# A change to a kernel

A Trainium2 kernel in raw Bass. Each change is traced through the code before it is run; then its result is given, and at the end why.

## The inputs

From the reference program:

~~~python
kernel_name = 'mk_seq_preln_d1_jaxref_r4_1cfabf'
_drawn_inputs = setup_inputs
def setup_inputs(seed: int=0):
    np.random.seed(seed)
    _w = jnp.asarray
    def _L0_attn_setup():
        import jax, jax.numpy as jnp
        import numpy as np
        import math
        DIM_EMB = 256
        DIM_QK = 256
        DIM_V = 256
        NORM_FACT = 1.0 / math.sqrt(DIM_EMB)
        key = jax.random.key(seed)
        k0, k1, k2, k3 = jax.random.split(key, 4)
        x = jax.random.normal(k0, (4, 1024, DIM_EMB), dtype=jnp.float32)
        s = 1.0 / math.sqrt(DIM_EMB)
        Wq = jax.random.uniform(k1, (DIM_QK, DIM_EMB), jnp.float32, -s, s)
        Wk = jax.random.uniform(k2, (DIM_QK, DIM_EMB), jnp.float32, -s, s)
        Wv = jax.random.uniform(k3, (DIM_V, DIM_EMB), jnp.float32, -s, s)
        return {'x': x, 'Wq': Wq, 'Wk': Wk, 'Wv': Wv}
    _L0_attn_in = _L0_attn_setup()
    def _L0_ffn_setup():
        import jax, jax.numpy as jnp
        import numpy as np
        B, S, D = (2, 512, 256)
        E, K, F = (16, 2, 128)
        FS = 256
        key = jax.random.key(seed)
        ks = jax.random.split(key, 8)
        def w(k, shape, fan_in):
            return jax.random.normal(k, shape, jnp.float32) / np.sqrt(fan_in).astype(np.float32)
        return {'x': jax.random.normal(ks[0], (B, S, D), jnp.float32), 'Wr': w(ks[1], (D, E), D), 'Wg': w(ks[2], (E, D, F), D), 'Wu': w(ks[3], (E, D, F), D), 'Wd': w(ks[4], (E, F, D), F), 'Sg': w(ks[5], (D, FS), D), 'Su': w(ks[6], (D, FS), D), 'Sd': w(ks[7], (FS, D), FS)}
    _L0_ffn_in = _L0_ffn_setup()
    _d = {'L0_attn_x': _L0_attn_in['x'], 'L0_attn_Wq': _L0_attn_in['Wq'], 'L0_attn_Wk': _L0_attn_in['Wk'], 'L0_attn_Wv': _L0_attn_in['Wv'], 'L0_ffn_Wr': _L0_ffn_in['Wr'], 'L0_ffn_Wg': _L0_ffn_in['Wg'], 'L0_ffn_Wu': _L0_ffn_in['Wu'], 'L0_ffn_Wd': _L0_ffn_in['Wd'], 'L0_ffn_Sg': _L0_ffn_in['Sg'], 'L0_ffn_Su': _L0_ffn_in['Su'], 'L0_ffn_Sd': _L0_ffn_in['Sd']}
    _x0 = _d['L0_attn_x']
    _d['L0_attn_x'] = jax.random.normal(jax.random.fold_in(jax.random.key(seed), 1), (8, 512, 256), dtype=_x0.dtype)
    del _x0
    return _d
def setup_inputs(seed=0):
    import zlib
    import numpy as np
    out = dict(_drawn_inputs(seed))
    spreads = {}
    factors = {}
    for name, (base, spread) in spreads.items():
        noise = np.random.default_rng([zlib.crc32(name.encode()), seed]).standard_normal(out[name].shape)
        drawn = base * np.exp(spread * noise) if base else spread * noise
        out[name] = jnp.asarray(drawn.astype(out[name].dtype))
    for name, factor in factors.items():
        out[name] = (out[name] * factor).astype(out[name].dtype)
    return out
~~~

## The kernel

This version passes the check below. Parts that the changes do not touch are left out, as marked.

~~~python
from contextlib import ExitStack
import concourse.bass as bass
from concourse import mybir
from concourse.alu_op_type import AluOpType as ALU
F32, F32R, BF16 = mybir.dt.float32, mybir.dt.float32r, mybir.dt.bfloat16
I32, U32 = mybir.dt.int32, mybir.dt.uint32
ACT = mybir.ActivationFunctionType
AX = mybir.AxisListType.X
P = 128
EPS = 1e-5
def block_kernel(nc, x_in, wq_in, wk_in, wv_in, wr_in, wg_in, wu_in, wd_in, sg_in, su_in, sd_in, out):
    B, N, D = x_in.shape
    E, _, F = wg_in.shape
    FS = sg_in.shape[1]
    NT = N // P
    DK = D // P
    FK = FS // P
    K = 2
    T = B * N
# ... lines 20 to 22 left out
    EARLY = 3
    XW = D + 4
    PAD_ROW = E * REGION
    WROW = 3 * D
# ... lines 27 to 29 left out
    x1_dram = nc.dram_tensor("x1_dram", [B, P, NT * D], F32, kind="Internal").ap()
    xn2_dram = nc.dram_tensor("xn2_dram", [B, P, NT * D], F32, kind="Internal").ap()
# ... lines 32 to 35 left out
    we_hi_dram = nc.dram_tensor("we_hi_dram", [P, E * WROW], F32, kind="Internal").ap()
    with ExitStack() as ctx:
# ... lines 38 to 41 left out
        ATTN_BYTES = 100 * 1024 + 256
        LATE_BYTES = 48 * 1024
        attn_start = -(-nc.sbuf_base // 32) * 32
        attn_area = sb("attn_area", [P, ATTN_BYTES // 4])
        late_start = -(-nc.sbuf_base // 32) * 32
        late_area = sb("late_area", [P, LATE_BYTES // 4])
        places = {}
        def place(area, key, name, shape, dt=F32):
            size = 4
            for n in shape[1:]:
                size *= n
            at = places.get(key, 0)
            places[key] = at + size
            assert at + size <= (ATTN_BYTES if area is attn_area else LATE_BYTES), name
            return nc.alloc_sbuf_tensor_at(name, shape, dt, offset=(attn_start if area is attn_area else late_start) + at)
        x = place(attn_area, "A", "x", [P, B, NT, D])
        xn = place(attn_area, "A", "xn", [P, NT, D])
# ... lines 59 to 68 stand in the diff
        wqk_lo = place(attn_area, "A", "wqk_lo", [P, DK, D], F32R)
        places["A"] += 256
        places["setup"] = places["A"]
        prob = place(attn_area, "A", "prob", [P, NT, N])
        pT_hi = place(attn_area, "A", "pT_hi", [P, NT, N], F32R)
        pT_lo = place(attn_area, "A", "pT_lo", [P, NT, N], F32R)
        wvT_hi = place(attn_area, "A", "wvT_hi", [P, DK, D], F32R)
        wvT_lo = place(attn_area, "A", "wvT_lo", [P, DK, D], F32R)
        wq = place(attn_area, "setup", "wq", [P, DK, D])
        wk = place(attn_area, "setup", "wk", [P, DK, D])
        wv = place(attn_area, "setup", "wv", [P, DK, D])
        wq_hi = place(attn_area, "setup", "wq_hi", [P, DK, D], F32R)
        wq_lo = place(attn_area, "setup", "wq_lo", [P, DK, D], F32R)
        wk_hi = place(attn_area, "setup", "wk_hi", [P, DK, D], F32R)
        wk_lo = place(attn_area, "setup", "wk_lo", [P, DK, D], F32R)
        sgu = place(attn_area, "setup", "sgu", [P, DK, 2 * FS])
        sd = place(attn_area, "setup", "sd", [P, FK, D])
        we_hi = place(attn_area, "C", "we_hi", [P, E * WROW], F32R)
        we_raw = place(late_area, "raw", "we_raw", [P, E * WROW])
        we_lo = place(late_area, "lo", "we_lo", [P, E * WROW], F32R)
        def also(tensor_key, name, shape, dt=F32):
            return place(attn_area, tensor_key, name, shape, dt)
        cx = [also("late rows", f"cx{i}", [P, 4, XW]) for i in range(2)]
        places["dxT"] = places["late rows"]
        cxT_hi = also("late rows", "cxT_hi", [P, 4 * DK, P], F32R)
        cxT_lo = also("late rows", "cxT_lo", [P, 4 * DK, P], F32R)
        dxT_hi = also("dxT", "dxT_hi", [P, DK, N], F32R)
        dxT_lo = also("dxT", "dxT_lo", [P, DK, N], F32R)
        places["hidden"] = places["late rows"]
        csilu = also("hidden", "csilu", [P, 4, F])
        ch = also("hidden", "ch", [P, 4, F])
        chT_hi = also("hidden", "chT_hi", [P, 4, P], F32R)
        chT_lo = also("hidden", "chT_lo", [P, 4, P], F32R)
        dh = also("late rows", "dh", [P, FK, N])
        dh_hi = also("late rows", "dh_hi", [P, FK, N], F32R)
        dh_lo = also("late rows", "dh_lo", [P, FK, N], F32R)
        cy = [also("late rows", f"cy{i}", [P, 4, D]) for i in range(2)]
        y = [place(attn_area, "D", "y0", [P, B, NT, D]), place(late_area, "D late", "y1", [P, B, NT, D])]
        places["D"] = 48 * 1024
        res_parts = [place(attn_area, "D", "res_early", [P, B // 2, NT, D]),
                     place(late_area, "D late", "res_late", [P, B // 2, NT, D])]
        res = [res_parts[b // (B // 2)][:, b % (B // 2), :, :] for b in range(B)]
        xn2 = [sb(f"xn2_{i}", [P, NT, XW]) for i in range(2)]
        we_hi_part = sb("we_hi_part", [P, 2 * WROW], F32R)
        sgu_hi, sgu_lo = sb("sgu_hi", [P, DK, 2 * FS], F32R), sb("sgu_lo", [P, DK, 2 * FS], F32R)
        sd_hi, sd_lo = sb("sd_hi", [P, FK, D], F32R), sb("sd_lo", [P, FK, D], F32R)
        wr = sb("wr", [P, DK, E])
        wr_hi, wr_lo = sb("wr_hi", [P, DK, E], F32R), sb("wr_lo", [P, DK, E], F32R)
        ident = sb("ident", [P, P])
        before = sb("before", [P, P], BF16)
# ... lines 119 to 136 left out
        logitT = sb("logitT", [E, N])
# ... lines 138 to 165 left out
        bank = [ctx.enter_context(nc.psum_tensor(f"bank{i}", [P, 512], F32)) for i in range(8)]
        names = """x0_in x1_in x_in w_in wv_in wr_in s_in raw_in
            consts pool_step
            wqk_raw_hi wqk_raw_lo wqk_done wvT_done wqk_h wqk_l wr_h wr_l s_h s_l
            bn0 bn1 mv0 mv1 pm0 pm1 ln0 ln1 xn_ready xn2_ready t1 t2 xh xl x2h x2l
            q_done qh ql v_done vh vl s_done mx e_done pt ptH ptL ps16 pscale o_done x1_done
            x1_out xn2_out0 xn2_out1
            logitsT_done logitT_read logits_done logit_read rt_top rt_pick rt_hot rt_over rt_exp rt_sum
            rank_done rank_read rt_row rt_rowpick rt_slot rt_best row_end
            token_cp token_next scattered0 scattered1 zero_fill
# ... lines 176 to 183 stand in the diff
        block = ctx.enter_context(nc.Block())
        def batches(eng, step):
            for i in range(2):
                step(i, i)
            with eng.Fori(0, (B - 4) // 2) as u:
                for par in range(2):
                    step(2 * u + (2 + par), par)
            for i in range(B - 2, B):
# ... lines 192 to 194 left out
        def below(i, n):
            return not isinstance(i, int) or i < n
        def quads(eng, step, body=2):
            for q in range(3):
                step(q, q % 4, first=(q == 0))
# ... lines 200 to 203 left out
        def rows_of(b):
            return [cx[0], cx[1], cx[0], xn2[0], xn2[1], cx[0], cx[1], xn2[0]][b]
        def of_tiles(engine, row, q):
            return nc.values_load_multi_w_load_instructions(
                tile_map[0:1, row, bass.ds(4 * q, 4)], engines=[engine], min_val=0,
                max_val=PAD_ROW if row == 0 else (E - 1) * WROW,
# ... lines 210 to 217 left out
        def _(sp):
# ... lines 219 to 223 left out
            sp.dma_start(x[:, 1, :, :].rearrange("p j d -> p (j d)"), x_v[1]).then_inc(S["x1_in"], 16)
            sp.dma_start(sgu[:, :, 0:FS], sg_in.rearrange("(k p) f -> p k f", p=P)).then_inc(S["s_in"], 16)
            sp.dma_start(sgu[:, :, FS:2 * FS], su_in.rearrange("(k p) f -> p k f", p=P)).then_inc(S["s_in"], 16)
            sp.dma_start(sd[:, :, :], sd_in.rearrange("(k p) e -> p k e", p=P)).then_inc(S["s_in"], 16)
            for b in range(2, B):
                sp.dma_start(x[:, b, :, :].rearrange("p j d -> p (j d)"), x_v[b]).then_inc(S["x_in"], 16)
            for e in range(E):
                w = we_raw[:, e * WROW:e * WROW + 2 * D].rearrange("p (k c f) -> p k c f", k=DK, c=2)
# ... lines 232 to 287 stand in the diff
                pad_tails(sp, mybir.EngineType.SP, 4 * u)
            sp.wait_ge(S["map_ready"], 2)
            sp.wait_ge(S["zero_fill"], 16 * (E + 1))
            sp.wait_ge(S["scattered0"], 16 * K * NT * B // 2)
            sp.wait_ge(S["scattered1"], 16 * K * NT * B // 2)
            sp.wait_ge(S["dt"], DK * EARLY)
            def load_quad(q, par):
                if at_least(q, 2):
                    sp.wait_ge(S["cgate"], q - 1)
                rows = of_tiles(mybir.EngineType.SP, 0, q)
                for s in range(4):
# ... lines 299 to 314 stand in the diff
                load_quad(2 * u + 5, 1)
                load_quad(2 * u + 6, 0)
            load_quad(QUADS - 1, 1)
            sp.wait_ge(S["ct"], 2 * QUADS)
            sp.wait_ge(S["cgate"], QUADS)
            load_rows(EARLY + 2)
            load_rows(EARLY + 3)
            sp.wait_ge(S["cdn"], 2 * QUADS)
            for b in range(B // 2, B):
                load_residual(b)
            sp.wait_ge(S["dt"], DK * (EARLY + 1))
            load_rows(EARLY + 4)
            def load_y(b):
                if b >= 4:
                    sp.wait_ge(S["y_summed"], b - 3)
                for k, rows in enumerate([y_second, y_best]):
                    sp.dma_start(y[k][:, b, :, :].rearrange("p j d -> p (j d)"), rows[b]).then_inc(S[f"y_in{b % 4}"], 16)
            def store_final(b):
                sp.wait_ge(S["y_added"], b + 1)
                if b >= EARLY:
                    sp.wait_ge(S["dsum"], b + 1)
                sp.dma_start(out_v[b], res[b].rearrange("p j d -> p (j d)")).then_inc(S["out_done"], 16)
# ... lines 337 to 344 left out
            sp.wait_ge(S["out_done"], 16 * B)
        @block.gpsimd
        def _(pool):
# ... lines 348 to 374 left out
            def scale_shift(i, k):
# ... lines 376 to 379 left out
                if not isinstance(i, int) or i >= 1:
                    pool.wait_ge(S["xn_ready" if k == 0 else "xn2_ready"], i)
# ... lines 382 to 385 left out
            def scatter(i, par):
# ... lines 387 to 391 left out
                g.tensor_scalar(token_no[:, :], token_no[:, :], float(N), None, ALU.add).then_inc(S["token_next"], 1)
# ... lines 393 to 396 left out
            def step(i, par):
                if at_least(i, 2):
                    scatter(i - 2, par)
                if below(i, B - 2):
# ... lines 401 to 404 left out
                cols = bass.ds(i * (2 * WROW), 2 * WROW)
                g.tensor_tensor(we_lo[:, cols], we_raw[:, cols], we_hi_part[:, :].bitcast(F32), ALU.subtract)\
# ... lines 407 to 413 left out
            def scatter_outputs(q, m, first=False, last=False):
                hold("cyr", 4 * q + 4)
                for s in range(4):
                    g.indirect_dma_start(y_by_token, bass.IndirectOffsetOnAxis(ap=dest[m][:, s:s + 1], axis=0),
                                         cy[m % 2][:, s, :], None, bounds_check=2 * T - 1,
                                         oob_is_err=False).then_inc(S[f"c_out{m % 2}"], 16)
            quads(pool, scatter_outputs, 4)
            for b in range(B):
                pool.wait_ge(S[f"y_in{b % 4}"], 32 * (b // 4 + 1))
                rows = [y[k][:, b, :, :].rearrange("p j d -> p (j d)") for k in range(K)]
                g.tensor_tensor(rows[0], rows[0], rows[1], ALU.add).then_inc(S["y_summed"], 1)
        @block.scalar
        def _(act):
            a = nc.scalar
            def hi(dst, src, done):
                return a.activation(dst, src, ACT.Copy).then_inc(S[done], 1)
            def normalise(i, k, par=0):
# ... lines 431 to 435 left out
                else:
                    dst, done = xn2[par], "xn2_ready"
# ... lines 438 to 445 left out
            def xT(i):
                for k in range(DK):
                    act.wait_ge(S["t1"], DK * i + k + 1)
                    hi(xT_hi[:, k, :], bank[k][:, :], "xh")
            def x2T(i):
                for k in range(DK):
                    act.wait_ge(S["t2"], DK * i + k + 1)
                    hi(x2T_hi[:, k, :], bank[6 + k][:, :], "x2h")
            def q(i):
                for m in range(DK):
                    act.wait_ge(S["q_done"], DK * i + m + 1)
                    hi(q_hi[:, m, :], bank[4 + m][:, :], "qh")
            def v(i):
                for m in range(2):
                    act.wait_ge(S["v_done"], 2 * i + m + 1)
                    hi(v_hi[:, 2 * m:2 * m + 2, :].rearrange("p j d -> p (j d)"), bank[2 + m][:, :], "vh")
            def exps(i, rows):
                for n in rows:
# ... lines 464 to 466 left out
            def pT(i, blocks):
                for m in blocks:
                    act.wait_ge(S["pt"], NT * i + m + 1)
                    hi(pT_hi[:, m, :], bank[(2 + m) % NT][:, :], "ptH")
            def logitsT(i):
                act.wait_ge(S["logitsT_done"], i + 1)
# ... lines 473 to 477 left out
            hi(wq_hi[:, :, :], wq[:, :, :], "wqk_raw_hi")
            hi(wk_hi[:, :, :], wk[:, :, :], "wqk_raw_hi")
            act.wait_ge(S["wr_in"], 16)
            hi(wr_hi[:, :, :], wr[:, :, :], "wr_h")
            normalise(0, 0)
            act.wait_ge(S["wqk_done"], 1)
            hi(wqk_hi[:, :, :].rearrange("p k d -> p (k d)"), bank[4][:, :], "wqk_h")
            act.wait_ge(S["wvT_done"], 1)
            hi(wvT_hi[:, :, :].rearrange("p k d -> p (k d)"), bank[5][:, :], "wqk_h")
            xT(0)
            act.wait_ge(S["s_in"], 48)
            hi(sgu_hi[:, :, :], sgu[:, :, :], "s_h")
            hi(sd_hi[:, :, :], sd[:, :, :], "s_h")
# ... lines 491 to 493 left out
            def step(i, par):
                exps(i, range(NT))
                if below(i, B - 1):
# ... lines 497 to 501 left out
                if below(i, B - 1):
# ... lines 503 to 505 left out
                if not below(i, B - 1):
                    d_x(0)
                if isinstance(i, int) and i == 0:
                    act.wait_ge(S["raw_in"], 16 * 3 * E)
                if at_least(i, 1):
                    act.wait_ge(S["we_hi_out"], 16 * i)
                    act.wait_ge(S["we_l"], i)
                hi(we_hi_part[:, :], we_raw[:, bass.ds(i * (2 * WROW), 2 * WROW)], "we_h")
                if at_least(i, 1):
                    gate_exp(i - 1)
                if below(i, B - 2):
                    normalise(i + 2, 0)
                if below(i, B - 1):
                    v(i + 1)
                else:
                    d_silu(0, 0)
                normalise(i, 1, par)
            def d_x(b):
                for k in range(DK):
                    act.wait_ge(S["dt"], DK * b + k + 1)
                    hi(dxT_hi[:, k, :], bank[k][:, :], "dxh")
            def d_silu(b, f):
                act.wait_ge(S["dgu"], FK * b + f + 1)
                if b >= 1:
                    act.wait_ge(S["dhl"], FK * b)
                a.activation(dh[:, f, :], bank[2 + 2 * f][:, :], ACT.Silu).then_inc(S["dsi"], 1)
            def d_h(b):
                if b >= 1:
                    act.wait_ge(S["ddn"], 2 * b)
                for f in range(FK):
                    act.wait_ge(S["dhm"], FK * b + f + 1)
                    hi(dh_hi[:, f, :], dh[:, f, :], "dhh")
            batches(act, step)
            d_silu(0, 1)
            x2T(B - 1)
            d_h(0)
            d_x(1)
# ... lines 543 to 553 stand in the diff
            def c_x(q):
                for h in range(2):
                    act.wait_ge(S["ct"], 2 * q + h + 1)
                    hi(cxT_hi[:, 4 * h:4 * h + 4, :].rearrange("p k t -> p (k t)"), bank[h][:, :], "cxh")
            def c_silu(q):
                for h in range(2):
                    act.wait_ge(S["cgu"], 2 * q + h + 1)
                    a.activation(csilu[:, 2 * h:2 * h + 2, :],
                                 bank[2 + h][:, :].rearrange("p (s c f) -> p s c f", s=2, c=2)[:, :, 0, :],
                                 ACT.Silu).then_inc(S["cs"], 1)
            def c_h(q):
                act.wait_ge(S["cth"], q + 1)
                hi(chT_hi[:, :, :].rearrange("p s t -> p (s t)"), bank[4][:, :], "chh")
            def c_y(q, m):
# ... lines 568 to 570 left out
                for s in range(4):
                    if s % 2 == 0:
                        act.wait_ge(S["cdn"], 2 * q + s // 2 + 1)
                    a.activation(cy[m % 2][:, s, :], bank[6 + s // 2][:, s % 2 * D:(s % 2 + 1) * D], ACT.Copy,
                                 scale=gate[m][:, s:s + 1]).then_inc(S["cyr"], 1)
            def c_step(q, m, first=False, last=False):
                c_silu(q)
                if not last:
                    c_x(q + 1)
                if not first:
# ... lines 581 to 588 stand in the diff
            for b in range(EARLY, B):
                d_silu(b, 0)
                d_silu(b, 1)
                if b + 1 < B:
                    d_x(b + 1)
                d_h(b)
        @block.vector
        def _(dve):
# ... lines 597 to 600 left out
            def lo(dst, src, hi_half, done):
                return v_.tensor_tensor(dst, src, hi_half.bitcast(F32), ALU.subtract).then_inc(S[done], 1)
# ... lines 603 to 620 left out
            def maxes(i, rows):
                for n in rows:
                    dve.wait_ge(S["s_done"], NT * i + n + 1)
                    v_.tensor_reduce(neg_max[:, n:n + 1], bank[n][:, :], AX, ALU.max, negate=True)\
                        .then_inc(S["mx"], 1)
            def xT(i):
                for k in range(DK):
                    dve.wait_ge(S["xh"], DK * i + k + 1)
                    lo(xT_lo[:, k, :], bank[k][:, :], xT_hi[:, k, :], "xl")
            def x2T(i):
                for k in range(DK):
                    dve.wait_ge(S["x2h"], DK * i + k + 1)
                    lo(x2T_lo[:, k, :], bank[6 + k][:, :], x2T_hi[:, k, :], "x2l")
            def q(i):
                for m in range(DK):
                    dve.wait_ge(S["qh"], DK * i + m + 1)
                    lo(q_lo[:, m, :], bank[4 + m][:, :], q_hi[:, m, :], "ql")
            def v(i):
                for m in range(2):
                    dve.wait_ge(S["vh"], 2 * i + m + 1)
                    lo(v_lo[:, 2 * m:2 * m + 2, :].rearrange("p j d -> p (j d)"), bank[2 + m][:, :],
                       v_hi[:, 2 * m:2 * m + 2, :].rearrange("p j d -> p (j d)"), "vl")
            def pT(i, blocks):
                for m in blocks:
                    dve.wait_ge(S["ptH"], NT * i + m + 1)
                    lo(pT_lo[:, m, :], bank[(2 + m) % NT][:, :], pT_hi[:, m, :], "ptL")
# ... lines 647 to 683 left out
            def route_b(i, par, at=5):
# ... lines 685 to 700 left out
                with nc.allow_low_precision(reason="whole numbers below 2**24"):
# ... lines 702 to 708 left out
            lo(wq_lo[:, :, :], wq[:, :, :], wq_hi[:, :, :], "wqk_raw_lo")
            dve.wait_ge(S["wqk_raw_hi"], 2)
            lo(wk_lo[:, :, :], wk[:, :, :], wk_hi[:, :, :], "wqk_raw_lo")
            dve.wait_ge(S["wr_h"], 1)
            lo(wr_lo[:, :, :], wr[:, :, :], wr_hi[:, :, :], "wr_l")
            stats(1, 0)
            dve.wait_ge(S["wqk_h"], 1)
            lo(wqk_lo[:, :, :].rearrange("p k d -> p (k d)"), bank[4][:, :],
               wqk_hi[:, :, :].rearrange("p k d -> p (k d)"), "wqk_l")
            dve.wait_ge(S["wqk_h"], 2)
            lo(wvT_lo[:, :, :].rearrange("p k d -> p (k d)"), bank[5][:, :],
# ... lines 720 to 722 left out
            lo(sgu_lo[:, :, :], sgu[:, :, :], sgu_hi[:, :, :], "s_l")
            dve.wait_ge(S["s_h"], 2)
            lo(sd_lo[:, :, :], sd[:, :, :], sd_hi[:, :, :], "s_l")
            q(0)
            v(0)
            def step(i, par):
# ... lines 729 to 731 left out
                if below(i, B - 1):
# ... lines 733 to 737 left out
                if below(i, B - 1):
                    q(i + 1)
                else:
                    d_x(0)
                if below(i, B - 2):
                    stats(i + 2, 0)
                if at_least(i, 1):
                    route_a(i - 1)
                residual(i)
                stats(i, 1)
                if below(i, B - 1):
                    v(i + 1)
            def d_x(b):
                for k in range(DK):
                    dve.wait_ge(S["dxh"], DK * b + k + 1)
                    lo(dxT_lo[:, k, :], bank[k][:, :], dxT_hi[:, k, :], "dxl")
            def d_mul(b, f):
                dve.wait_ge(S["dsi"], FK * b + f + 1)
                v_.tensor_tensor(dh[:, f, :], dh[:, f, :], bank[3 + 2 * f][:, :], ALU.mult).then_inc(S["dhm"], 1)
            def d_h(b):
                for f in range(FK):
                    dve.wait_ge(S["dhh"], FK * b + f + 1)
                    lo(dh_lo[:, f, :], dh[:, f, :], dh_hi[:, f, :], "dhl")
            def add_shared(b, to):
                for m in range(2):
                    dve.wait_ge(S["ddn"], 2 * b + m + 1)
                    rows = to[:, 2 * m:2 * m + 2, :].rearrange("p j d -> p (j d)")
# ... lines 765 to 772 stand in the diff
            d_mul(0, 1)
            x2T(B - 1)
            d_h(0)
            d_x(1)
            route_a(B - 1, at=1)
            add_early(0)
            route_b(B - 1, 1, at=0)
# ... lines 780 to 787 stand in the diff
                instruction.then_inc(S["map_step"], 1)
                made[0] += 1
                dve.wait_ge(S["map_step"], made[0])
            chained(v_.tensor_tensor(count[:, :], next_row[:, :], region_start[:, :], ALU.subtract))
            chained(v_.tensor_scalar(count_i[:, :], count[:, :], float(P - 1), None, ALU.add))
            chained(v_.tensor_scalar(tiles_i[:, :], count_i[:, :], P.bit_length() - 1, None, ALU.logical_shift_right))
            chained(v_.tensor_copy(tiles_of[:, :], tiles_i[:, :]))
            chained(v_.tensor_tensor_scan(tile_end[:, :], ones_e[:, :], tiles_of[:, :], 0.0, ALU.mult, ALU.add))
            chained(v_.tensor_scalar(passed[:, :], tile_end[:, :], tile_no[:, 0:1], None, ALU.is_le))
            chained(v_.tensor_reduce(tcol[:, 0:1], passed[:, :], AX, ALU.add))
            chained(v_.tensor_tensor(passed_tiles[:, :], passed[:, :], tiles_of[:, :], ALU.mult))
            chained(v_.tensor_reduce(tcol[:, 1:2], passed_tiles[:, :], AX, ALU.add))
            chained(v_.tensor_tensor(tcol[:, 2:3], tile_no[:, :], tcol[:, 1:2], ALU.subtract))
            chained(v_.tensor_scalar(tcol[:, 3:4], tcol[:, 0:1], float(REGION), float(-PAD_ROW), ALU.mult, ALU.add))
            chained(v_.scalar_tensor_tensor(tcol[:, 6:7], tcol[:, 2:3], float(P), tcol[:, 3:4], ALU.mult, ALU.add))
            chained(v_.tensor_tensor(tcol[:, 4:5], tile_no[:, :], tile_end[:, E - 1:E], ALU.is_lt))
            v_.tensor_scalar(tile_vals[:, 0:1], tcol[:, 6:7], tcol[:, 4:5], float(PAD_ROW), ALU.mult, ALU.add)\
                .then_inc(S["map_vals"], 1)
# ... lines 806 to 813 stand in the diff
            v_.tensor_copy(tile_expert[:, :], bank[0][:, 2 * TILES:3 * TILES]).then_inc(S["map_ready"], 1)
            d_mul(2, 1)
            d_h(2)
            add_early(2)
            def c_x(q):
                for h in range(2):
                    dve.wait_ge(S["cxh"], 2 * q + h + 1)
                    lo(cxT_lo[:, 4 * h:4 * h + 4, :].rearrange("p k t -> p (k t)"), bank[h][:, :],
# ... lines 822 to 828 left out
            def c_h(q):
                dve.wait_ge(S["chh"], q + 1)
                lo(chT_lo[:, :, :].rearrange("p s t -> p (s t)"), bank[4][:, :],
                   chT_hi[:, :, :].rearrange("p s t -> p (s t)"), "chl")
            def c_gate(q, m):
                rows = cx[m % 2]
                if isinstance(q, int) and q == 0:
                    dve.wait_ge(S["cx_in0"], 64)
                v_.tensor_tensor(is_best[m][:, :], rows[:, :, D + 1], tile_expert[:, bass.ds(4 * q, 4)], ALU.is_equal)\
                    .then_inc(S["cbest"], 1)
                dve.wait_ge(S["cbest"], q + 1)
                v_.scalar_tensor_tensor(dest[m][:, :], is_best[m][:, :], float(T), rows[:, :, D], ALU.mult, ALU.add)\
                    .then_inc(S["cdest"], 1)
                v_.tensor_tensor(gate_best[m][:, :], is_best[m][:, :], rows[:, :, D + 2], ALU.mult)\
                    .then_inc(S["cdest"], 1)
                dve.wait_ge(S["cdest"], 2 * q + 2)
                v_.tensor_tensor(gate[m][:, :], gate_best[m][:, :], rows[:, :, D + 3], ALU.max)\
                    .then_inc(S["cgate"], 1)
            def c_step(q, m, first=False, last=False):
                c_mul(q)
                if not last:
                    c_x(q + 1)
                c_h(q)
                if not last:
                    c_gate(q + 1, (m + 1) % 4)
            dve.wait_ge(S["map_ready"], 2)
            c_x(0)
            c_gate(0, 0)
# ... lines 857 to 863 stand in the diff
            d_x(EARLY)
            due = 0
            for b in range(EARLY, B):
                d_mul(b, 0)
                d_mul(b, 1)
                if b + 1 < B:
                    d_x(b + 1)
                d_h(b)
# ... lines 872 to 874 left out
                if b > EARLY:
                    dve.wait_ge(S["y_added"], b)
                    add_shared(b - 1, res[b - 1])
            for b in range(due, B):
                add_experts(b)
            dve.wait_ge(S["y_added"], B)
            add_shared(B - 1, res[B - 1])
        @block.tensor
        def _(pe):
# ... lines 884 to 899 left out
            def T2(i, par):
                pe.wait_ge(S["xn2_ready"], i + 1)
                transposes(xn2[par], bank[6:8], "t2")
            def Q(i):
                pe.wait_ge(S["xl"], DK * (i + 1))
                for m in range(DK):
                    cols = slice(m * P, (m + 1) * P)
                    product(bank[4 + m][:, :], [(wqk_hi[:, k, cols], wqk_lo[:, k, cols], xT_hi[:, k, :], xT_lo[:, k, :])
                                                for k in range(DK)]).then_inc(S["q_done"], 1)
            def V(i):
                for j in range(NT):
                    cols = slice(j * P, (j + 1) * P)
                    last = product(bank[2 + j // 2][:, j % 2 * D:(j % 2 + 1) * D],
                                   [(xT_hi[:, k, cols], xT_lo[:, k, cols], wvT_hi[:, k, :], wvT_lo[:, k, :])
# ... lines 914 to 916 left out
            def scores(i, rows):
                for n in rows:
                    cols = slice(n * P, (n + 1) * P)
                    product(bank[n][:, :], [(q_hi[:, k, cols], q_lo[:, k, cols], xT_hi[:, k, :], xT_lo[:, k, :])
                                            for k in range(DK)]).then_inc(S["s_done"], 1)
            def logitsT(i):
                pe.wait_ge(S["x2l"], DK * (i + 1))
                product(bank[2][0:E, :], [(wr_hi[:, k, :], wr_lo[:, k, :], x2T_hi[:, k, :], x2T_lo[:, k, :])
                                          for k in range(DK)]).then_inc(S["logitsT_done"], 1)
# ... lines 926 to 950 left out
            for m in range(DK):
                cols = slice(m * P, (m + 1) * P)
                last = product(bank[4][:, m * D:(m + 1) * D],
                               [(wq_hi[:, k, cols], wq_lo[:, k, cols], wk_hi[:, k, :], wk_lo[:, k, :])
# ... lines 955 to 961 left out
            def step(i, par):
# ... lines 963 to 969 left out
                if below(i, B - 1):
# ... lines 971 to 975 left out
                for m in range(NT):
                    if m >= 2 and below(i, B - 1):
# ... lines 978 to 982 left out
                if below(i, B - 1):
# ... lines 984 to 990 left out
                if not below(i, B - 1):
                    d_t(0)
                for n in range(NT):
                    if n == 2 and at_least(i, 1):
                        logits(i - 1)
                    cols = slice(n * P, (n + 1) * P)
                    mm = product(bank[6 + n // 2][:, n % 2 * D:(n % 2 + 1) * D],
                                 [(pT_hi[:, m, cols], pT_lo[:, m, cols], v_hi[:, m, :], v_lo[:, m, :])
# ... lines 999 to 1001 left out
                if not below(i, B - 1):
                    pe.wait_ge(S["dxl"], DK)
# ... lines 1004 to 1007 left out
                if below(i, B - 1):
# ... lines 1009 to 1011 left out
            def d_t(b):
                pe.wait_ge(S[f"dx_in{b}"], 16)
                if b >= 1:
                    pe.wait_ge(S["dxl"], DK * b)
                transposes(rows_of(b), bank[0:2], "dt")
            def d_gu(b, f, between=lambda: None):
                pe.wait_ge(S["dxl"], DK * (b + 1))
                if b >= 1:
                    pe.wait_ge(S["dhm"], FK * b - FK + f + 1)
                for c in range(2):
                    if c:
                        between()
                    cols = slice(c * FS + f * P, c * FS + (f + 1) * P)
                    last = product(bank[2 + 2 * f + c][:, :],
                                   [(sgu_hi[:, k, cols], sgu_lo[:, k, cols], dxT_hi[:, k, :], dxT_lo[:, k, :])
                                    for k in range(DK)])
                last.then_inc(S["dgu"], 1)
            def d_dn(b, between=lambda: None):
                pe.wait_ge(S["dhl"], FK * (b + 1))
                if b >= 1:
                    pe.wait_ge(S["dsum"], b)
                for n in range(NT):
                    if n == 2:
                        between()
                    cols = slice(n * P, (n + 1) * P)
                    last = product(bank[6 + n // 2][:, n % 2 * D:(n % 2 + 1) * D],
                                   [(dh_hi[:, f, cols], dh_lo[:, f, cols], sd_hi[:, f, :], sd_lo[:, f, :])
                                    for f in range(FK)])
                    if n % 2:
                        last.then_inc(S["ddn"], 1)
            batches(pe, step)
            pe.wait_ge(S["logit_read"], B - 1)
            d_gu(0, 0)
            pe.wait_ge(S["rank_read"], B - 2)
            d_gu(0, 1)
            T2(B - 1, 1)
            pe.wait_ge(S["rank_read"], B - 1)
            d_t(1)
            pe.wait_ge(S["dhm"], 1)
            logitsT(B - 1)
# ... lines 1052 to 1063 stand in the diff
                          ident[0:TILES, 0:TILES], start=True, stop=True)
# ... lines 1065 to 1073 stand in the diff
                for h in range(2):
                    for s in range(2):
                        for k in range(DK):
                            at = (s * DK + k) * P
                            last = t_.transpose(bank[h][:, at:at + P], cx[par][:, 2 * h + s, k * P:(k + 1) * P],
                                                ident[:, :])
                    last.then_inc(S["ct"], 1)
            def c_gu(q):
                at = of_tiles(mybir.EngineType.PE, 1, q)
                for s in range(4):
                    if s % 2 == 0:
                        pe.wait_ge(S["cxl"], 2 * q + s // 2 + 1)
                    last = product(bank[2 + s // 2][:, s % 2 * 2 * F:(s % 2 + 1) * 2 * F],
                                   [(cxT_hi[:, s * DK + k, :], cxT_lo[:, s * DK + k, :],
                                     we_hi[:, bass.ds(at[s] + k * D, D)], we_lo[:, bass.ds(at[s] + k * D, D)])
# ... lines 1089 to 1097 left out
            def c_dn(q):
# ... lines 1099 to 1102 left out
                else:
                    pe.wait_ge(S["dsum"], EARLY)
                for s in range(4):
                    last = product(bank[6 + s // 2][:, s % 2 * D:(s % 2 + 1) * D],
                                   [(chT_hi[:, s, :], chT_lo[:, s, :],
                                     we_hi[:, bass.ds(at[s] + 2 * D, D)], we_lo[:, bass.ds(at[s] + 2 * D, D)])])
                    if s % 2:
                        last.then_inc(S["cdn"], 1)
            def c_step(q, m, first=False, last=False):
                c_gu(q)
                if not last:
                    c_t(q + 1, (m + 1) % 2)
                if not first:
# ... lines 1116 to 1121 stand in the diff
            for b in range(EARLY, B):
                d_gu(b, 0)
                d_gu(b, 1)
                if b + 1 < B:
                    d_t(b + 1)
                if b > EARLY:
                    d_dn(b - 1)
                else:
                    pe.wait_ge(S["cyr"], 4 * QUADS)
            d_dn(B - 1)
_INS = ["L0_attn_x", "L0_attn_Wq", "L0_attn_Wk", "L0_attn_Wv", "L0_ffn_Wr", "L0_ffn_Wg", "L0_ffn_Wu", "L0_ffn_Wd",
        "L0_ffn_Sg", "L0_ffn_Su", "L0_ffn_Sd"]
def kernel(**inputs):
# ... lines 1135 to 1140 left out
    for name in _INS:
        a = _np.ascontiguousarray(inputs[name])
        arrays[f"in_{name}"] = a
        args.append(nc.dram_tensor(f"in_{name}", a.shape, _mybir.dt.from_np(a.dtype), kind="ExternalInput").ap())
    args.append(nc.dram_tensor("out_0", inputs[_INS[0]].shape, _mybir.dt.float32, kind="ExternalOutput").ap())
# ... lines 1146 to 1148 left out
~~~

## The check

Each version is built for the chip and then run in the instruction-level simulator with its race detector on. The run must end, and the outputs must be finite and agree with the reference within bounds. A version can fail by a data race, a semaphore race, a deadlock, NaN or inf, wrong values, a read of memory that it has not written, or a refusal by the build. The simulator fills memory that was never written with NaN and refuses most reads of bytes that still belong to an earlier tile.

## Change 1, to the kernel above

~~~diff
--- before.py
+++ after.py
@@ -59,10 +59,10 @@
         xT_hi = place(attn_area, "A", "xT_hi", [P, DK, N], F32R)
         xT_lo = place(attn_area, "A", "xT_lo", [P, DK, N], F32R)
         q_hi = place(attn_area, "A", "q_hi", [P, DK, N], F32R)
+        v_hi = place(attn_area, "A", "v_hi", [P, NT, D], F32R)
+        v_lo = place(attn_area, "A", "v_lo", [P, NT, D], F32R)
         x2T_hi = place(attn_area, "A", "x2T_hi", [P, DK, N], F32R)
         x2T_lo = place(attn_area, "A", "x2T_lo", [P, DK, N], F32R)
-        v_hi = place(attn_area, "A", "v_hi", [P, NT, D], F32R)
-        v_lo = place(attn_area, "A", "v_lo", [P, NT, D], F32R)
         places["late rows"] = places["A"]
         q_lo = place(attn_area, "A", "q_lo", [P, DK, N], F32R)
         wqk_hi = place(attn_area, "A", "wqk_hi", [P, DK, D], F32R)
@@ -176,8 +176,8 @@
             map_step map_vals map_done map_ready
             we_h we_l we_hi_out we_hi_in
             cx_in0 cx_in1 ct cxh cxl cgu cs chm cth chh chl cdn cyr c_out0 c_out1 cbest cdest cgate
-            dx_in0 dx_in1 dx_in2 dx_in3 dx_in4 dx_in5 dx_in6 dx_in7 dt dxh dxl dgu dsi dhm dhh dhl ddn dsum r_in0 r_in1 r_out0 r_out1
-            res_in y_in0 y_in1 y_in2 y_in3 y_added y_summed out_done""".split()
+            dx_in0 dx_in1 dx_in2 dx_in3 dx_in4 dx_in5 dx_in6 dx_in7 dt dxh dxl dgu dsi dhm dhh dhl ddn dsum
+            res_in0 res_in1 res_in2 res_in3 res_in4 res_in5 res_in6 res_in7 y_in0 y_in1 y_in2 y_in3 y_added y_summed out_done""".split()
         S = {n: sem(n) for n in names}
         def copies(k):
             return S[f"bn{k}"], S[f"mv{k}"], S[f"pm{k}"], S[f"ln{k}"]
@@ -232,56 +232,56 @@
                 sp.dma_start(w[:, :, 0, :], wg_in[e].rearrange("(k p) f -> p k f", p=P)).then_inc(S["raw_in"], 16)
                 sp.dma_start(w[:, :, 1, :], wu_in[e].rearrange("(k p) f -> p k f", p=P)).then_inc(S["raw_in"], 16)
                 sp.dma_start(we_raw[:, e * WROW + 2 * D:(e + 1) * WROW], wd_in[e]).then_inc(S["raw_in"], 16)
+            def load_rows(b):
+                sp.dma_start(rows_of(b)[:, :, 0:D], xn2_dram[b].rearrange("p (j d) -> p j d", j=NT))\
+                    .then_inc(S[f"dx_in{b}"], 16)
+            def load_residual(b):
+                sp.dma_start(res[b].rearrange("p j d -> p (j d)"), x1_dram[b]).then_inc(S[f"res_in{b}"], 16)
+            def load_weights_hi(first, last):
+                cols = slice(first * WROW, last * WROW)
+                sp.dma_start(we_hi[:, cols].bitcast(F32), we_hi_dram[:, cols]).then_inc(S["we_hi_in"], 16)
             def store_batch(i, par):
-                if not below(i, B - 1):
-                    early_rows()
+                if not below(i, B - 2):
+                    early_loads(i)
                 sp.wait_ge(S["we_h"], i + 1)
                 sp.nop(nofuse=True)
                 sp.dma_start(we_hi_dram[:, bass.ds(i * (2 * WROW), 2 * WROW)], we_hi_part[:, :].bitcast(F32))\
                     .then_inc(S["we_hi_out"], 16)
                 if not below(i, B - 1):
-                    early_loads()
+                    last_loads()
                 sp.wait_ge(S["x1_done"], i + 1)
                 sp.dma_start(x1_dram[bass.ds(i, 1), :, :].rearrange("b p n -> (b p) n"),
                              x[:, bass.ds(i, 1), :, :].rearrange("p b j d -> p (b j d)")).then_inc(S["x1_out"], 16)
                 sp.wait_ge(S["xn2_ready"], i + 1)
                 sp.dma_start(xn2_dram[bass.ds(i, 1), :, :].rearrange("b p (j d) -> (b p) j d", j=NT),
                              xn2[par][:, :, 0:D]).then_inc(S[f"xn2_out{par}"], 16)
-            def load_rows(b):
-                sp.dma_start(rows_of(b)[:, :, 0:D], xn2_dram[b].rearrange("p (j d) -> p j d", j=NT))\
-                    .then_inc(S[f"dx_in{b}"], 16)
-            def load_residual_early(b):
-                sp.dma_start(cy[b % 2][:, :, :].rearrange("p j d -> p (j d)"), x1_dram[b])\
-                    .then_inc(S[f"r_in{b % 2}"], 16)
-            def store_residual_early(b):
-                sp.wait_ge(S["dsum"], b + 1)
-                sp.dma_start(x1_dram[b], cy[b % 2][:, :, :].rearrange("p j d -> p (j d)"))\
-                    .then_inc(S[f"r_out{b % 2}"], 16)
-            def load_weights_hi(half):
-                cols = slice(half * 8 * WROW, (half + 1) * 8 * WROW)
-                sp.dma_start(we_hi[:, cols].bitcast(F32), we_hi_dram[:, cols]).then_inc(S["we_hi_in"], 16)
-            def early_rows():
-                sp.wait_ge(S["xn2_out0"], 8 * B)
-                sp.wait_ge(S["xn2_out1"], 8 * B - 16)
-                sp.wait_ge(S["s_done"], NT * B)
-                load_rows(0)
-                load_rows(1)
-            def early_loads():
+            def early_loads(i):
+                if i == B - 2:
+                    sp.wait_ge(S["we_hi_out"], 16 * i)
+                    sp.wait_ge(S["x1_out"], 16 * i)
+                    sp.wait_ge(S["xn2_ready"], i)
+                    load_weights_hi(0, 8)
+                else:
+                    sp.wait_ge(S["xn2_out0"], 8 * B)
+                    sp.wait_ge(S["xn2_out1"], 8 * B - 16)
+                    sp.wait_ge(S["s_done"], NT * B)
+                    load_rows(0)
+                    load_rows(1)
+            def last_loads():
                 sp.wait_ge(S["we_hi_out"], 16 * B)
+                load_weights_hi(12, E)
                 sp.wait_ge(S["x1_out"], 16 * (B - 1))
-                sp.wait_ge(S["xn2_ready"], B - 1)
-                load_weights_hi(0)
                 sp.wait_ge(S["o_done"], 2 * B)
-                load_residual_early(0)
-                load_residual_early(1)
+                load_residual(0)
+                load_residual(1)
                 sp.wait_ge(S["dt"], DK)
                 load_rows(2)
             batches(sp, store_batch)
             sp.wait_ge(S["x1_out"], 16 * B)
-            load_weights_hi(1)
-            store_residual_early(0)
-            sp.wait_ge(S["r_out0"], 16)
-            load_residual_early(2)
+            load_weights_hi(8, 12)
+            sp.wait_ge(S["logitsT_done"], B)
+            load_residual(2)
+            load_residual(3)
             sp.dma_start(rows_by_expert[PAD_ROW:PAD_ROW + P, :], pads[:, :]).then_inc(S["zero_fill"], 16)
             sp.wait_ge(S["row_end"], 1)
             with sp.Fori(0, E // 4 - 1) as u:
@@ -299,16 +299,8 @@
                     sp.dma_start(cx[par][:, s, :], rows_by_expert[bass.ds(rows[s], P), :]).then_inc(S[f"cx_in{par}"], 16)
             load_quad(0, 0)
             load_quad(1, 1)
-            store_residual_early(1)
-            store_residual_early(2)
             load_rows(EARLY)
             load_rows(EARLY + 1)
-            sp.wait_ge(S["r_out0"], 32)
-            sp.wait_ge(S["r_out1"], 16)
-            def load_residual(b):
-                sp.dma_start(res[b].rearrange("p j d -> p (j d)"), x1_dram[b]).then_inc(S["res_in"], 16)
-            for b in range(B // 2):
-                load_residual(b)
             for q in range(2, 5):
                 load_quad(q, q % 2)
             with sp.Fori(0, (QUADS - 6) // 2) as u:
@@ -543,11 +535,11 @@
             logitsT(B - 1)
             gate_exp(B - 1)
             d_silu(1, 0)
-            d_silu(1, 1)
             d_x(2)
-            d_h(1)
             act.wait_ge(S["row_end"], 1)
             pad_tails(act, mybir.EngineType.Activation, E - 4)
+            d_silu(1, 1)
+            d_h(1)
             d_silu(2, 0)
             d_silu(2, 1)
             d_h(2)
@@ -581,8 +573,6 @@
                     c_y(q - 1, (m - 1) % 4)
                 c_h(q)
             c_x(0)
-            act.wait_ge(S["r_out0"], 32)
-            act.wait_ge(S["r_out1"], 16)
             quads(act, c_step, 4)
             c_y(QUADS - 1, (QUADS - 1) % 4)
             d_x(EARLY)
@@ -765,8 +755,8 @@
                     last = v_.tensor_tensor(rows, bank[6 + m][:, :], rows, ALU.add)
                 last.then_inc(S["dsum"], 1)
             def add_early(b):
-                dve.wait_ge(S[f"r_in{b % 2}"], 16 * (b // 2 + 1))
-                add_shared(b, cy[b % 2])
+                dve.wait_ge(S[f"res_in{b}"], 16)
+                add_shared(b, res[b])
             batches(dve, step)
             d_mul(0, 0)
             route_b(B - 2, 0, at=1)
@@ -780,8 +770,8 @@
             dve.wait_ge(S["rank_read"], B)
             v_.tensor_copy(row_end[0:1, :], next_row[0:1, :]).then_inc(S["row_end"], 1)
             d_mul(1, 0)
+            d_x(2)
             d_mul(1, 1)
-            d_x(2)
             d_h(1)
             made = [0]
             def chained(instruction):
@@ -806,8 +796,8 @@
             v_.tensor_scalar(tile_vals[:, 1:2], tcol[:, 0:1], float(E - 1), float(WROW), ALU.min, ALU.mult)\
                 .then_inc(S["map_vals"], 1)
             v_.tensor_scalar(expert_wide[:, :], pads[:, 0:P], tcol[:, 0:1], None, ALU.add).then_inc(S["map_vals"], 1)
+            d_mul(2, 0)
             add_early(1)
-            d_mul(2, 0)
             dve.wait_ge(S["map_done"], 1)
             v_.tensor_copy(tile_map[:, :, :].rearrange("a c t -> a (c t)"), bank[0][0:1, 0:2 * TILES])\
                 .then_inc(S["map_ready"], 1)
@@ -857,7 +847,8 @@
             quads(dve, c_step, 4)
             def add_experts(b):
                 dve.wait_ge(S["y_summed"], b + 1)
-                dve.wait_ge(S["res_in"], 16 * B)
+                if b >= EARLY:
+                    dve.wait_ge(S[f"res_in{b}"], 16)
                 rows = res[b].rearrange("p j d -> p (j d)")
                 v_.tensor_tensor(rows, rows, y[0][:, b, :, :].rearrange("p j d -> p (j d)"), ALU.add)\
                     .then_inc(S["y_added"], 1)
@@ -1052,12 +1043,12 @@
             pe.wait_ge(S["dxl"], 2 * DK)
             d_dn(0, between=lambda: logits(B - 1, at=1))
             d_gu(1, 0, between=lambda: rank(B - 1, at=0))
-            d_gu(1, 1)
             pe.wait_ge(S["logit_read"], B)
             pe.wait_ge(S["rank_read"], B)
             d_t(2)
+            d_gu(1, 1)
+            d_gu(2, 0)
             d_dn(1)
-            d_gu(2, 0)
             pe.wait_ge(S["map_vals"], 3)
             for c in range(2):
                 t_.matmul(bank[0][0:1, c * TILES:(c + 1) * TILES], tile_vals[0:TILES, c:c + 1],
@@ -1065,9 +1056,8 @@
             t_.matmul(bank[0][:, 2 * TILES:3 * TILES], expert_wide[0:TILES, :], ident[0:TILES, 0:TILES],
                       start=True, stop=True).then_inc(S["map_done"], 1)
             d_gu(2, 1)
-            d_dn(2)
             pe.wait_ge(S["map_ready"], 2)
-            pe.wait_ge(S["we_hi_in"], 32)
+            pe.wait_ge(S["we_hi_in"], 48)
             pe.wait_ge(S["we_l"], B)
             def c_t(q, par):
                 pe.wait_ge(S[f"cx_in{par}"], 32 * (q - par) + 64)
@@ -1116,6 +1106,7 @@
                     c_dn(q - 1)
                 c_ht(q)
             c_t(0, 0)
+            d_dn(2)
             quads(pe, c_step)
             c_dn(QUADS - 1)
             d_t(EARLY)
~~~

### Trace

1. Hunks in order.
 - Placement: `v_hi`, `v_lo` move ahead of `x2T_hi`, `x2T_lo` in key "A".
 - Names: `r_in*`, `r_out*`, `res_in` go; `res_in0..7` come.
 - SP `store_batch`: `early_loads(i)` at i = 6 and 7, `last_loads()` at 7; `we_hi` loaded in three pieces; `res[0..3]` loaded directly; `cy` no longer stages residuals.
 - SP after the first two quad loads: the rest of the round trip through `x1_dram` removed.
 - ACT: `d_x(2)` moves ahead of `d_silu(1, 1)`, and `pad_tails` ahead of it too; `r_out*` waits removed.
 - DVE: `add_early` adds into `res[b]`; `d_x(2)` moves before `d_mul(1, 1)`; `d_mul(2, 0)` before `add_early(1)`; `add_experts` waits per batch.
 - PE: `d_t(2)` before `d_gu(1, 1)`; `d_gu(2, 0)` before `d_dn(1)`; `we_hi_in` 48; `d_dn(2)` after `c_t(0, 0)`.

2. Placement in bytes per partition: x 0–32768, xn –36864, xT_hi –40960, xT_lo –45056, q_hi –49152, v_hi –53248, v_lo –57344, x2T_hi –61440, x2T_lo –65536. "late rows" still starts at 65536, so the total is unchanged. `res_early` starts at 49152, so res[0] = v_hi, res[1] = v_lo, res[2] = x2T_hi, res[3] = x2T_lo.

3. `we_hi` pieces, 3072 bytes per expert. (0, 8) covers 0–24576, x[0..5]. At i = 6 the waits are `we_hi_out` 96 (experts 0–11 stored), `x1_out` 96 and `xn2_ready` 6, so batches 0–5 are stored and normalised. Closed by `sp.wait_ge(S["xn2_ready"], i)`.
 (12, 16) covers 36864–49152: xT_hi, xT_lo, q_hi. SP has already waited `s_done` 32. Could V(7) still read xT? V uses banks 2 and 3, ACT drains `v(i + 1)` before `exps(i + 1)`, and scores rows 2 and 3 use the same banks, so V(7) must precede those scores. The Trainium skill's TensorE page says matmuls complete in program order. Closed.
 (8, 12) covers 24576–36864: x[6], x[7], xn, after `x1_out` 128 and `xn2_ready` 8, as that range was before. Three DMAs give 48, matching `pe.wait_ge(S["we_hi_in"], 48)`.

4. Residual loads. res[0] and res[1] go over v_hi and v_lo after `sp.wait_ge(S["o_done"], 2 * B)`, the last product that reads v. res[2] and res[3] go over x2T after `logitsT_done` 8, its last reader. `x1_out` 112 covers x1_dram[0..1], and 128 covers [2..3]. Does SP waiting for `logitsT_done` close a cycle? PE reaches `logitsT(B - 1)` after `d_t(1)`, fed by `dx_in1`, issued in `early_loads(7)`. No later SP action stands among the printed lines before it. The old SP wait for `dsum` 1 was later still. Closed.

5. Semaphores `res_in0..7` each take one DMA: 0, 1 in `last_loads`, 2, 3 after the batches, 4–7 in the later loop. `add_early(b)` waits `res_in{b}` for 0–2, and `add_experts` for 3–7. Each reaches 16 with one producer. No shared-count ambiguity remains.

6. `cy` is now first written by `c_y`, so dropping ACT's `r_out` waits removes nothing needed. res[0..2] keep their sums in place; "C" ends at 49152 and "late rows" starts at 65536, so nothing printed overwrites them.

7. PE reorder around batch 1. New queue: `d_gu(1, 0)`, waits `logit_read` 8 and `rank_read` 8, `d_t(2)`, `d_gu(1, 1)`, `d_gu(2, 0)`, `d_dn(1)`. What does `d_gu(1, 1)` read? `dxT_hi[:, k, :], dxT_lo[:, k, :]`, which must still hold batch 1. There is a single `dxT_hi` and a single `dxT_lo`, shape [P, DK, N], with no parity.
 Who overwrites them? ACT `d_x(2)`: `act.wait_ge(S["dt"], DK * b + k + 1)`, that is 5 then 6, then `hi(dxT_hi[:, k, :], bank[k][:, :], "dxh")`. DVE `d_x(2)` waits `dxh` 5 and 6 and writes `dxT_lo`.
 Who raises `dt` to 5 and 6? `d_t(2)`, which now stands before `d_gu(1, 1)` on PE. In the old order `dt` 5 implied that `d_gu(1, 1)` had finished, because matmuls complete in order. The new `dt` 5 implies only `d_gu(1, 0)`.

8. Does another wait rescue it? `d_gu(1, 1)` waits `dxl` 4 (batch 1 halves, already met by `d_t(2)`'s own wait) and `dhm` 2 - 2 + 1 + 1 = 2, met by batch 0. ACT's queue is `d_silu(1, 0)`, `d_x(2)`, `pad_tails`, `d_silu(1, 1)`. `d_silu(1, 0)` waits `dgu` 3, from `d_gu(1, 0)`. The `dgu` 4 wait, which proves `d_gu(1, 1)` done, now comes after `d_x(2)`. DVE's queue is `d_mul(1, 0)`, `d_x(2)`, `d_mul(1, 1)`; `d_mul(1, 0)` needs only `dsi` 3. Neither engine waits for `d_gu(1, 1)` before writing dxT.
 In time, PE goes from `d_t(2)` straight into two products of 512 columns each, with several matmuls over hi and lo parts for k = 0 and 1. ACT may start its copy into `dxT_hi[:, 0, :]` once `dt` is 5. The write and the reads of the same bytes are unordered. The value effect would be batch 2 tokens in batch 1's second hidden half.

9. Correct use elsewhere: the tail loop issues `d_gu(b, 0)`, `d_gu(b, 1)`, then `d_t(b + 1)`, so its `dt` does cover both readers. The start of batch 2 is fine too: `d_gu(2, 0)` waits `dxl` 6.

10. Other reorders. `d_gu(2, 0)` waits `dhm` 3 from `d_mul(1, 0)`, reachable. `d_dn(1)` waits `dhl` 4 and `dsum` 1; DVE reaches both without `d_dn(1)`. `add_early(1)` before the map copies needs `ddn` 4, issued before the map matmuls. Moving `pad_tails` earlier on ACT needs `row_end`, which DVE raises before `d_mul(1, 0)`. No cycle.
 `c_t(0, 0)` before `d_dn(2)`: `c_x(0)` overwrites dxT (cxT shares 73856–82048) after `ct` 1, behind `d_gu(2, 1)`. csilu and ch overlay dh, but wait on `cgu`, behind `d_dn(2)`. chT overlays dh_hi and follows `cth`, later still. Closed.

11. Weighing: layout, residual loads and counts hold. One fault remains, ACT (and DVE) `d_x(2)` against PE `d_gu(1, 1)` on `dxT_hi` / `dxT_lo`. No wait orders them on any schedule, so the race detector should report it before any comparison of values.

Verdict before the run: it fails with a data race (chance of passing: 4 in 100).

### Result

The version failed with a data race.

~~~text
RaceCondition: Single-core race (core 0)
WRITE(dxT_hi_82) without proper synchronization with prior op READ(dxT_hi_82) which is PE instruction #1485, but this WRITE is only synchronized with PE instructions through #1472.
Prior Instruction I-4636 :  PE Matmult out=[dt.float32@bank5_set:[[512, 128], [1, 512]]] in=[dt.float32r@dxT_hi_82_set:[[1024, 128], [1, 512]], dt.float32r@sgu_lo_set+384:[[1024, 128], [1, 128]]] start_tensor_calc=False stop_tensor_calc=False tile_size=(128, 128) tile_position=(0, 0) 
Current Instruction I-1763 : ACT Activation wait:S[dt]>=5 out=[dt.float32r@dxT_hi_82_set:[[1024, 128], [1, 512]]] in=[dt.float32@bank0_set:[[512, 128], [1, 512]], 0, 1, 0] func=ActivationFunctionType.Copy  update:S[dxh]++1
~~~

## Trying a fix

Steps 7 and 8 found it: bank5 and sgu_lo+384 (c = 1, f = 1) identify `d_gu(1, 1)`, PE #1485; `S[dt]>=5` is ACT's `d_x(2)`, synchronised only through #1472. ACT needs `dgu` 4 before overwriting; `dxh` passes it to DVE, preserving PE's new order.

~~~diff
--- before.py
+++ after.py
@@ -514,4 +514,6 @@
                 normalise(i, 1, par)
             def d_x(b):
+                if b >= 1:
+                    act.wait_ge(S["dgu"], FK * b)
                 for k in range(DK):
                     act.wait_ge(S["dt"], DK * b + k + 1)
~~~

`dgu` 4 arrives with the last product of `d_gu(1, 1)`, so both halves of `dxT` are free before ACT writes, and DVE follows through `dxh`. The new risk is a cycle, but `d_gu(1, 1)` needs only `dxl` 4 and `dhm` 2, both reached before `d_x(2)`. For other batches the wait is already met by `d_silu`. The remaining doubt is a second race hidden in the moved loads or the overlays. Chance of passing: 83 in 100.

The patched version passed the check.

The run confirms that one wait in ACT's `d_x` closes the race and brings no deadlock in the simulator; the patched version was not run on a chip. The patch cures the fault. It keeps `d_t(2)` early, and holds back the rewriting of `dxT_hi` and `dxT_lo` until the whole of `d_gu(1, 1)` is done, although each slice needs only the matmuls that read that slice. That `last` in `d_gu` is the final matmul of its product rests on the left-out `product`; the pass supports it.

## Why change 1 failed

A write must be ordered after the last reader of the bytes, not only after its own source; the rule comes from the code and the message. Before the change `d_gu(1, 1)` preceded `d_t(2)` on PE, so the transposes' `dt` also vouched for those reads, since the Trainium skill's TensorE page has matmuls complete in order. A chip would be exposed too, since engines order only through semaphores; the corruption itself is not run.

The trace in hindsight. The forecast was right, by the true cause. Steps 7 and 8 decided it and hold. Step 3's claim that V(7) precedes those scores rests on left-out PE lines, and step 7's `dt` increment sits in the left-out `transposes`; the message supports the latter. The pass of the patched version, with only a wait added in ACT's `d_x`, settles for the simulator the doubts closed in steps 3, 4, 5 and 10 on the loads, counts and reordering. The DVE write to `dxT_lo` in step 8 was exposed by the same order, but the message names only the ACT write; the added wait reaches DVE through `dxh` and covers both.

To carry over. When a producer such as `d_t(b + 1)` is hoisted above a consumer of batch b on an in-order engine, check each single-buffered tile whose rewrite is gated only by that producer's semaphore, since the semaphore no longer vouches for the remaining reads.
